# A change to a kernel

A Trainium2 kernel in raw Bass for eight cores. Each change is traced through the code before it is run; then its result is given, and at the end why.

## The inputs

From the reference program:

~~~python
kernel_name = 'mk_seq_postln_d1_jaxref_4096_a620c1'
def setup_inputs(seed: int = 0):
    np.random.seed(seed)
    _w = jnp.asarray
    def _L0_attn_setup():
        import jax, jax.numpy as jnp
        import numpy as np
        from jax import lax
        BLOCK_LEN = 128
        NEG_INF = -1000000000.0
        key = jax.random.key(seed)
        ks = jax.random.split(key, 8)
        N, L, Dm = (2, 8192, 4096)
        W, H, dh = (1024, 16, 64)
        s = lambda fan: 1.0 / np.sqrt(fan)
        return {'inputs': jax.random.normal(ks[0], (N, L, Dm), jnp.float32), 'conv_w': jax.random.normal(ks[1], (3, Dm, 3 * W), jnp.float32) * s(3 * Dm), 'conv_b': jnp.zeros((3 * W,), jnp.float32), 'wq': jax.random.normal(ks[2], (W, H, dh), jnp.float32) * s(W), 'bq': jnp.zeros((H, dh), jnp.float32), 'wk': jax.random.normal(ks[3], (W, H, dh), jnp.float32) * s(W), 'bk': jnp.zeros((H, dh), jnp.float32), 'wv': jax.random.normal(ks[4], (W, H, dh), jnp.float32) * s(W), 'bv': jnp.zeros((H, dh), jnp.float32), 'wo': jax.random.normal(ks[5], (H, dh, W), jnp.float32) * s(H * dh), 'bo': jnp.zeros((W,), jnp.float32), 'proj_w': jax.random.normal(ks[6], (W, Dm), jnp.float32) * s(W), 'proj_b': jnp.zeros((Dm,), jnp.float32)}
    _L0_attn_in = _L0_attn_setup()
    def _L0_ffn_setup():
        import jax, jax.numpy as jnp
        import numpy as np
        B, L, H, Dh, M = (4, 2048, 16, 256, 1024)
        D = H * Dh
        key = jax.random.key(seed)
        kx, ku, kd, kp = jax.random.split(key, 4)
        x = jax.random.normal(kx, (B, L, D), dtype=jnp.float32)
        up = jax.random.normal(ku, (H, Dh, M), dtype=jnp.float32)
        down = jax.random.normal(kd, (H, M, Dh), dtype=jnp.float32)
        perm = jax.random.permutation(kp, D)
        return {'x': x, 'up': up, 'down': down, 'perm': perm}
    _L0_ffn_in = _L0_ffn_setup()
    _d = {
        "L0_attn_inputs": _L0_attn_in["inputs"],
        "L0_attn_conv_w": _L0_attn_in["conv_w"],
        "L0_attn_conv_b": _L0_attn_in["conv_b"],
        "L0_attn_wq": _L0_attn_in["wq"],
        "L0_attn_bq": _L0_attn_in["bq"],
        "L0_attn_wk": _L0_attn_in["wk"],
        "L0_attn_bk": _L0_attn_in["bk"],
        "L0_attn_wv": _L0_attn_in["wv"],
        "L0_attn_bv": _L0_attn_in["bv"],
        "L0_attn_wo": _L0_attn_in["wo"],
        "L0_attn_bo": _L0_attn_in["bo"],
        "L0_attn_proj_w": _L0_attn_in["proj_w"],
        "L0_attn_proj_b": _L0_attn_in["proj_b"],
        "L0_ffn_up": _L0_ffn_in["up"],
        "L0_ffn_down": _L0_ffn_in["down"],
        "L0_ffn_perm": _L0_ffn_in["perm"],
    }
    _x0 = _d["L0_attn_inputs"]
    _d["L0_attn_inputs"] = jax.random.normal(jax.random.fold_in(jax.random.key(seed), 1), (1, 8192, 4096), dtype=_x0.dtype)
    del _x0
    return _d
~~~

## The kernel

This version passes the check below.

~~~python
import numpy as np
import ml_dtypes
import concourse.bass as bass
import concourse.mybir as mybir
from contextlib import ExitStack
from concourse.bass_utils import run_bass_kernel_spmd
F32 = mybir.dt.float32
BF16 = mybir.dt.bfloat16
I32 = mybir.dt.int32
AF = mybir.ActivationFunctionType
ALU = mybir.AluOpType
AX = mybir.AxisListType
NCORE = 8
T = 1024
D = 4096
W = 1024
H = 16
CO = 3072
NB = 8
NG = 8
GROUPS = ([(c, g) for g in range(NG) for c in (0, 1)]
          + [(c, g) for c in range(2, 22) for g in range(NG)]
          + [(22, 4), (22, 5), (23, 4), (22, 6), (23, 5), (22, 7), (23, 6), (22, 1),
             (23, 7), (22, 2), (23, 1), (22, 3), (23, 2), (22, 0), (23, 3), (23, 0)])
FIRST = {c: min(i for i, cg in enumerate(GROUPS) if cg[0] == c) for c in range(24)}
LAST = {c: max(i for i, cg in enumerate(GROUPS) if cg[0] == c) for c in range(24)}
EVAC0 = {LAST[c] + (1 if c == 22 else 2): c for c in range(23)}
EVAC1 = {LAST[c] + (3 if 0 < c < 22 else 2): c for c in range(23)}
SEMS = ['cset', 'ck', 'xst0', 'xst1', 'xst2', 'xst3', 'xst4',
        'wst0', 'wst1', 'wst2', 'wld',
        'dve_v', 'dve_t', 'dve_u', 'act_u', 'pe_u', 'act_a', 'dve_ev',
        'dve_const', 'dve_khz',
        'pe_f', 'act_f',
        'pe_sc', 'dve_red', 'act_exp', 'dve_soft', 'dve_p', 'pe_tp', 'dve_pt',
        'pe_o', 'act_o',
        'xs0', 'xs1', 'xs2', 'yst0', 'yst1', 'yst2',
        'pe_pj', 'dve_s1', 'act_sq', 'pe_st',
        'act_fq', 'pe_fm', 'pe_fe', 'dve_f', 'act_sd',
        'dve_n', 'dve_yp', 'pe_up', 'act_g', 'pe_dn', 'dve_s2', 'act_c', 'pe_s2',
        'dve_lo', 'dve_lt']
SEMS += [f'wl{n}' for n in range(9)] + [f'pwg{n}' for n in range(9)] + [f'yl{n}' for n in range(8)]
SEMS += [f'sct{n}' for n in range(8)]
TASKS = [(h, 0) for h in range(H)] + [(h, 1) for h in range(H - 1, -1, -1)]
NT = len(TASKS)
NR = 24
NW = 9
WSLOT = (5, 4, 0, 1, 2, 3, 6, 7, 8)
RELOAD = H - NW
def wslot(t):
    h, hf = TASKS[t]
    if hf and h < RELOAD:
        owner = H - 1 - (RELOAD - 1 - h)
        return WSLOT[owner % NW], (3 if owner >= NW else 2)
    return WSLOT[h % NW], (2 if h >= NW else 1)
def bf(t, o32, *shape):
    n = int(np.prod(shape))
    ap = t[:, o32:o32 + n // 2].bitcast(BF16)
    return fold(ap, shape)
def f32(t, o32, *shape):
    n = int(np.prod(shape))
    return fold(t[:, o32:o32 + n], shape)
def fold(ap, shape):
    if len(shape) == 1:
        return ap
    names = [f"d{i}" for i in range(len(shape))]
    return ap.rearrange("p (" + " ".join(names) + ") -> p " + " ".join(names),
                        **{n: s for n, s in zip(names, shape)})
class Mem:
    def __init__(self, nc, ent):
        self.nc = nc
        self.dram(nc)
        sb = lambda n, s, d: ent(nc.sbuf_tensor(n, s, d))
        self.c_ident = sb("c_ident", [128, 128], BF16)
        self.c_mask = sb("c_mask", [128, 128], BF16)
        self.c_perm = sb("c_perm", [128, 32], I32)
        self.c_convb = sb("c_convb", [128, 24], F32)
        self.c_bq = sb("c_bq", [128, 8], F32)
        self.c_bqs = sb("c_bqs", [128, 8], F32)
        self.c_bk = sb("c_bk", [128, 8], F32)
        self.c_bv = sb("c_bv", [128, 8], F32)
        self.c_bo = sb("c_bo", [128, 8], F32)
        self.c_ones = sb("c_ones", [128, 64], BF16)
        self.c_onesf = sb("c_onesf", [128, 128], F32)
        self.c_eps = sb("c_eps", [128, 1], F32)
        AR = sb("AR", [128, 52256], F32)
        AR1 = AR[:, 0:16384]
        AR2 = AR[:, 16384:32768]
        AR3 = AR[:, 32768:45056]
        SC = AR[:, 45056:49152]
        SC2 = AR[:, 49152:50720]
        self.PS = ent(nc.psum_tensor("PS", [128, 8, 512], F32))
        self.V = bf(AR, 0, 32, 4, 512)
        self.xstage5 = f32(AR, 32768, 5, 2, 2, 513)
        self.wstage = f32(AR, 45056, 3, 3, 512)
        self.U = bf(AR, 49664, 2, 4, 4, 128)
        self.Uf = bf(AR, 49664, 2, 4, 512)
        self.Uneg = bf(AR, 43264, 2, 4, 128)
        self.Unegf = bf(AR, 43264, 2, 512)
        self.tsum = f32(AR, 51712, 512)
        self.half = sb("half", [128, 512], F32)[:, :]
        self.qh = bf(AR1, 0, 8, 1024)
        self.khLz = f32(AR1, 4096, 4096)
        self.khHz = f32(AR1, 8192, 4096)
        self.khL = bf(AR1, 4096, 8, 1024)
        self.khH = bf(AR1, 8192, 8, 1024)
        self.vh = bf(AR1, 12288, 8, 1024)
        self.R = f32(AR, 0, NR, 2, 512)
        self.Wring = bf(AR, 24576, NW, 4096)
        self.Wup = bf(AR, 24576, NW, 2, 2, 1024)[:, :, 0, :, :]
        self.Wdn = bf(AR, 24576, NW, 2, 8, 256)[:, :, 1, :, :]
        self.yp = bf(AR, 45056, 4, 2, 512)
        self.hid = bf(AR, 43008, 2, 2, 8, 512)[:, :, 0, :, :]
        self.mean = f32(AR, 49168, 2, 512)
        self.rstd = f32(AR, 50192, 2, 512)
        self.sstat = bf(AR, 51216, 2, 2, 512)
        self.xstage = f32(AR, 40960, 3, 2, 513)
        self.s1 = [f32(AR, o, 2, 512) for o in (32768, 33792, 47104)]
        self.s1bf = bf(AR, 48144, 2, 2, 512)
        self.sqbf = bf(AR, 51216, 2, 2, 512)
        self.wq = bf(AR2, 0, 8, 1024)
        self.wk = bf(AR2, 4096, 8, 1024)
        self.wv = bf(AR2, 8192, 8, 1024)
        self.pwq = bf(AR2, 0, 4, 8, 1024)
        self.qkv = bf(AR3, 0, 24, 1024)
        self.o = bf(AR3, 0, 8, 1024)
        self.ao = bf(AR3, 4096, 8, 1024)
        self.wo = bf(AR, 45056, 8, 1024)
        self.pwstage = ([bf(AR, 50720 + 512 * n, 1024) for n in range(3)]
                        + [bf(AR, 40960 + 512 * n, 1024) for n in range(6)])
        self.p = [bf(SC2, 0, 8, 128), bf(self.half, 0, 8, 128)]
        self.pT4 = bf(SC2, 512, 2, 8, 128)
        self.pT2 = bf(SC2, 512, 2, 1024)
        self.nmx = f32(SC2, 1536, 8)
        self.ssum8 = f32(SC2, 1544, 8)
        self.rec8 = f32(SC2, 1552, 8)
        self.flat = self.PS[:, :, :].rearrange("p b n -> p (b n)")
        self.ptbank = self.PS[:, 4, :].bitcast(BF16)
    def dram(self, nc):
        def ein(n, s, d):
            return nc.dram_tensor(n, s, d, kind="ExternalInput")
        self.xeo = ein("xeo", [16, 128, 2, 2, 513], F32)
        self.xT = [ein(f"xT{n}", [D, 513], F32) for n in range(2)]
        self.conv_w = ein("conv_w", [24, NG, 128, 3, 512], F32)
        self.conv_b = ein("conv_b", [128, 24], F32)
        self.d_wq = ein("wq", [W, W], F32)
        self.d_wk = ein("wk", [W, W], F32)
        self.d_wv = ein("wv", [W, W], F32)
        self.d_bq = ein("bq", [128, 8], F32)
        self.d_bk = ein("bk", [128, 8], F32)
        self.d_bv = ein("bv", [128, 8], F32)
        self.d_wo = ein("wo", [W, W], F32)
        self.d_bo = ein("bo", [128, 8], F32)
        self.d_pw = ein("proj_w", [D, W], F32)
        self.d_ffn = ein("ffn", [H, 128, 4096], F32)
        self.d_perm = ein("perm", [128, 32], I32)
        self.d_mask = ein("mask", [128, 128], BF16)
        self.d_ident = ein("ident", [128, 128], BF16)
        self.out = [nc.dram_tensor(f"out{n}", [D, 512], F32, kind="ExternalOutput")
                    for n in range(2)]
        self.y = nc.dram_tensor("y", [8, 128, 2, 512], F32, kind="Internal")
    def bank(self, b):
        return self.PS[:, b, :]
    def pw(self, n):
        return self.pwq[:, n // 8, :, (n % 8) * 128:(n % 8 + 1) * 128]
    def sum1(self, p):
        if p < 16:
            return self.R[:, p, :, :]
        if p < 24:
            return self.s1[(p - 16) % 3]
        return self.R[:, 47 - p, :, :]
    def fbank(self, f):
        return (6 if f >= 24 else 0) + f % 2
    def obank(self):
        return self.PS[:, 5, :].rearrange("p (j n) -> p j n", j=4)
    def scores(self, pr):
        return self.flat[:, pr * 1024:(pr + 1) * 1024]
def qkv(half):
    return ([('q', m, half) for m in range(8)] + [('k', m, half) for m in range(8)]
            + [('v', 4 * half + b, mh) for b in range(4) for mh in range(2)])
PWORD = tuple(range(24, 32)) + tuple(range(24))
def pwbuf(n):
    return (n % 3, n // 3 + 1) if n < 16 else (3 + (n - 16) % 6, (n - 16) // 6 + 1)
def between():
    q1 = qkv(1)
    turn = [('p', n, 0) for n in range(32)]
    seq, ends = qkv(0), []
    for it in range(16):
        if it < 7:
            n = 4 if it < 3 else 3
            seq += q1[:3] + turn[:1] + q1[3:n] + turn[1:2]
            q1 = q1[n:]
        elif it == 7:
            seq += turn[:2]
        else:
            seq += turn[:2] + [('w', it - 8, 0)]
        turn = turn[2:]
        ends.append(len(seq))
    return tuple(seq + [('w', m, 1) for m in range(8)]), tuple(ends)
FILL, FEND = between()
NF = len(FILL)
FTURN = tuple(f for f, e in enumerate(FILL) if e[0] == 'p')
def tensor_prog(t, M, S):
    for i, (c, g) in enumerate(GROUPS):
        t.wait_ge(S['act_u'], i + 1)
        t.wait_ge(S['dve_u'], i + 1)
        if c < 2:
            t.wait_ge(S['dve_v'], 2 * g + 2)
        elif i == 0 or GROUPS[i - 1][0] != c:
            t.wait_ge(S['dve_ev'], 2 * (c - 1))
        for k in range(4):
            if c < 2:
                neg = M.Uneg[:, i % 2, k, :]
                parts = [(0, M.U[:, i % 2, 0, k, :]), (1, M.U[:, i % 2, 2, k, :]),
                         (1, M.U[:, i % 2, 3, k, :]), (2, M.U[:, i % 2, 2, k, :]),
                         (2, neg), (3, M.U[:, i % 2, 1, k, :])]
            else:
                parts = [(j, M.U[:, i % 2, u, k, :]) for j, u in enumerate((0, 2, 3, 1))]
            for n, (j, u) in enumerate(parts):
                again = n > 0 and parts[n - 1][0] == j
                more = n + 1 < len(parts) and parts[n + 1][0] == j
                first = i == FIRST[c] and k == 0
                mm = t.matmul(M.bank((c % 2) * 4 + j), u, M.V[:, g * 4 + k, j, :],
                              start=first and not again,
                              stop=(i == LAST[c] and k == 3 and not more))
        mm.then_inc(S['pe_u'], 1)
    def fill(f):
        kind, a, b = FILL[f]
        bank = M.fbank(f)
        if f >= 2:
            t.wait_ge(S['act_f'], f - 1)
        if f == 24:
            t.wait_ge(S['dve_ev'], 48)
        if kind in 'qkv':
            t.wait_ge(S['wld'], {'q': 16, 'k': 32, 'v': 48}[kind])
            t.wait_ge(S['dve_ev'], 48 if kind == 'v' else 46)
            for k in range(8):
                if kind == 'q':
                    l, r = M.wq[:, k, a * 128:(a + 1) * 128], M.qkv[:, k, b * 512:(b + 1) * 512]
                elif kind == 'k':
                    l, r = M.wk[:, k, a * 128:(a + 1) * 128], M.qkv[:, 8 + k, b * 512:(b + 1) * 512]
                else:
                    l, r = M.qkv[:, 16 + k, a * 128:(a + 1) * 128], M.wv[:, k, b * 512:(b + 1) * 512]
                mm = t.matmul(M.bank(bank), l, r, start=(k == 0), stop=(k == 7))
        elif kind == 'p':
            buf, use = pwbuf(a)
            t.wait_ge(S[f'pwg{buf}'], 16 * use)
            turned = M.bank(bank).bitcast(BF16)
            for k in range(8):
                mm = t.transpose(turned[:, k * 128:(k + 1) * 128],
                                 M.pwstage[buf][:, k * 128:(k + 1) * 128], M.c_ident[:, :])
        else:
            t.wait_ge(S['wld'], 64)
            t.wait_ge(S['act_o'], 16 if b else 8)
            for c in range(8):
                mm = t.matmul(M.bank(bank), M.wo[:, c, a * 128:(a + 1) * 128],
                              M.o[:, c, b * 512:(b + 1) * 512], start=(c == 0), stop=(c == 7))
        mm.then_inc(S['pe_f'], 1)
    def scores(it):
        b, hg, pr = it // 2, it % 2, it % 2
        sc8 = M.scores(pr).rearrange("p (j n) -> p j n", j=8)
        if it == 0:
            t.wait_ge(S['act_f'], 24)
            t.wait_ge(S['dve_khz'], 2)
        if it == 8:
            t.wait_ge(S['act_f'], FEND[6])
        if it >= 2:
            t.wait_ge(S['act_exp'], it - 1)
        for hl in range(8):
            h = hg * 8 + hl
            kh = M.khH if h % 2 else M.khL
            t.matmul(sc8[:, hl, :], M.qh[:, h // 2, b * 128:(b + 1) * 128],
                     kh[:, h // 2, b * 128:(b + 1) * 128],
                     start=(hl % 4 == 0), stop=False)
        for hl in range(8):
            mm = t.matmul(sc8[:, hl, :], M.c_ident[:, :], M.c_mask[:, :],
                          start=False, stop=(hl % 4 == 3))
        mm.then_inc(S['pe_sc'], 1)
    for f in range(24):
        fill(f)
    scores(0)
    for it in range(16):
        b, hg, pr = it // 2, it % 2, it % 2
        f0, f1 = 24 if it == 0 else FEND[it - 1], FEND[it]
        if it < 15:
            scores(it + 1)
        fill(f0)
        t.wait_ge(S['dve_p'], it + 1)
        if it >= 1:
            t.wait_ge(S['dve_pt'], it)
        for hl in range(8):
            mm = t.transpose(M.ptbank[:, hl * 128:(hl + 1) * 128],
                             M.p[pr][:, hl, :], M.c_ident[:, :])
        mm.then_inc(S['pe_tp'], 1)
        fill(f0 + 1)
        t.wait_ge(S['dve_pt'], it + 1)
        if it >= 1:
            t.wait_ge(S['act_o'], it)
        ob = M.obank()
        for hl in range(8):
            h = hg * 8 + hl
            off = (h % 2) * 64
            mm = t.matmul(ob[off:off + 64, hl // 2, :],
                          M.vh[:, b, h * 64:(h + 1) * 64], M.pT4[:, pr, hl, :],
                          start=True, stop=True,
                          tile_position=(0, 64) if h % 2 else None)
        mm.then_inc(S['pe_o'], 1)
        for f in range(f0 + 2, f1):
            fill(f)
    for f in range(FEND[15], NF):
        fill(f)
    def fin_mean(k, bank):
        t.wait_ge(S['act_fq'], k + 1)
        t.matmul(M.bank(bank), M.c_onesf[0:64, :], M.half[0:64, :],
                 start=True, stop=True).then_inc(S['pe_fm'], 1)
    def fin_sq(k, bank):
        if bank == 7:
            t.wait_ge(S['dve_f'], 4 * k + 1)
        t.matmul(M.bank(bank), M.c_onesf[64:128, :], M.half[64:128, :],
                 start=True, stop=True).then_inc(S['pe_fe'], 1)
    def colsums(s, q, first, last):
        for j in range(2):
            t.matmul(M.PS[0:64, 6, :], M.c_ones[:, :], s[:, j, :],
                     start=(first and j == 0), stop=(last and j == 1))
        for j in range(2):
            mm = t.matmul(M.PS[64:128, 6, :], M.c_ones[:, :], q[:, j, :],
                          start=(first and j == 0), stop=(last and j == 1),
                          tile_position=(0, 64))
        return mm
    def stats(p):
        t.wait_ge(S['act_sq'], p + 1)
        if p == 16:
            t.wait_ge(S['act_fq'], 1)
        colsums(M.s1bf[:, p % 2, :, :], M.sqbf[:, p % 2, :, :],
                p % 16 == 0, p % 16 == 15).then_inc(S['pe_st'], 1)
    t.wait_ge(S['act_f'], NF)
    t.wait_ge(S['cset'], 3)
    for i in range(64):
        hf, n = i // 32, i % 32
        if i >= 4:
            t.wait_ge(S['dve_s1'], i - 3)
        for k in range(8):
            mm = t.matmul(M.bank(i % 4), M.pw(n)[:, k, :],
                          M.ao[:, k, hf * 512:(hf + 1) * 512],
                          start=(k == 0), stop=(k == 7))
        mm.then_inc(S['pe_pj'], 1)
        if i % 2 and i >= 5:
            stats((i - 5) // 2)
        if i == 39:
            fin_mean(0, 4)
            fin_sq(0, 5)
    def up(n):
        slot, load = wslot(n)
        t.wait_ge(S[f'wl{slot}'], 16 * load)
        t.wait_ge(S['dve_yp'], n + 1)
        if n == 0:
            t.wait_ge(S['dve_s1'], 64)
        for mp in range(4):
            turn = 4 * n + mp
            if turn >= 2:
                t.wait_ge(S['act_g'], turn - 1)
            for m in range(2):
                col = (2 * mp + m) * 128
                for kc in range(2):
                    mm = t.matmul(M.bank(2 * (turn % 2) + m),
                                  M.Wup[:, slot, kc, col:col + 128], M.yp[:, n % 4, kc, :],
                                  start=(kc == 0), stop=(kc == 1))
            mm.then_inc(S['pe_up'], 1)
    def down(n):
        slot, _ = wslot(n)
        t.wait_ge(S['act_g'], 4 * n + 4)
        if n == 0:
            t.wait_ge(S['dve_f'], 3)
        else:
            t.wait_ge(S['dve_s2'], n)
        for dh in range(2):
            for mc in range(8):
                mm = t.matmul(M.bank(4 + dh), M.Wdn[:, slot, mc, dh * 128:(dh + 1) * 128],
                              M.hid[:, n % 2, mc, :], start=(mc == 0), stop=(mc == 7))
        mm.then_inc(S['pe_dn'], 1)
    def stats2(n):
        t.wait_ge(S['act_c'], n + 1)
        if n % 16 == 0:
            t.wait_ge(S['act_fq'], 2 + n // 16)
        colsums(M.sstat[:, 0, :, :], M.sstat[:, 1, :, :],
                n % 16 == 0, n % 16 == 15).then_inc(S['pe_s2'], 1)
    up(0)
    stats(30)
    stats(31)
    for n in range(NT):
        if n + 1 < NT:
            up(n + 1)
        if n == 17:
            fin_mean(2, 7)
        down(n)
        if n == 2:
            fin_sq(1, 7)
        if n == 0:
            fin_mean(1, 7)
        if n == 17:
            fin_sq(2, 7)
        if n >= 1:
            stats2(n - 1)
    stats2(NT - 1)
    t.wait_ge(S['act_g'], 4 * NT)
    fin_mean(3, 0)
    fin_sq(3, 1)
def vector_prog(v, M, S):
    xst = [S[f'xst{n}'] for n in range(5)]
    wst = [S[f'wst{n}'] for n in range(3)]
    def inputs(xg):
        v.wait_ge(xst[xg % 5], 16 * (xg // 5 + 1))
        e, o = M.xstage5[:, xg % 5, :, 0, :], M.xstage5[:, xg % 5, :, 1, :]
        e0, e1, o0, o1 = e[:, :, 0:512], e[:, :, 1:513], o[:, :, 0:512], o[:, :, 1:513]
        out = M.V[:, 2 * xg:2 * xg + 2, :, :]
        v.tensor_sub(out[:, :, 0, :], e0, e1)
        v.tensor_add(out[:, :, 1, :], o0, e1)
        v.tensor_sub(out[:, :, 2, :], e1, o0)
        v.tensor_sub(out[:, :, 3, :], o1, o0).then_inc(S['dve_v'], 1)
    nt = 0
    gathered = M.qkv.rearrange("p c (b r n) -> p c b r n", b=8, r=2)
    def half_out(c, sign, r, last_u):
        nonlocal nt
        ps = [M.bank((c % 2) * 4 + j) for j in range(4)]
        v.wait_ge(S['act_a'], c + 1)
        v.wait_ge(S['dve_u'], last_u)
        v.wait_ge(S['dve_ev'], 2 * c + r)
        v.scalar_tensor_tensor(M.tsum, ps[2], sign, M.half,
                               ALU.mult, ALU.add).then_inc(S['dve_t'], 1)
        nt += 1
        v.wait_ge(S['dve_t'], nt)
        v.tensor_add(gathered[:, c, :, r, :],
                     M.tsum.rearrange("p (b n) -> p b n", b=8),
                     ps[3 if r else 0].rearrange("p (b n) -> p b n", b=8)
                     ).then_inc(S['dve_ev'], 1)
    for i, (c, g) in enumerate(GROUPS):
        if i == 16:
            v.wait_ge(S['ck'], 128)
            v.tensor_scalar_mul(M.c_bqs[:, :], M.c_bq[:, :], 0.125).then_inc(S['dve_const'], 1)
        if c == 0:
            inputs(2 * g)
        if c == 1:
            inputs(2 * g + 1)
        w = M.wstage[:, i % 3, :, :]
        v.wait_ge(wst[i % 3], 16 * (i // 3 + 1))
        if i:
            v.wait_ge(S['dve_u'], i)
        n_out = sum(e < i for e in EVAC0) + sum(e < i for e in EVAC1)
        if n_out:
            v.wait_ge(S['dve_ev'], n_out)
        if c < 2:
            if i >= 2:
                v.wait_ge(S['pe_u'], i - 1)
            v.tensor_add(M.Uf[:, i % 2, 2, :], w[:, 0, :], w[:, 1, :]).then_inc(S['dve_u'], 1)
            continue
        v.tensor_add(M.tsum, w[:, 0, :], w[:, 1, :]).then_inc(S['dve_t'], 1)
        nt += 1
        if i >= 2:
            v.wait_ge(S['pe_u'], i - 1)
        v.wait_ge(S['dve_t'], nt)
        v.tensor_add(M.Uf[:, i % 2, 2, :], M.tsum, w[:, 2, :])
        v.tensor_sub(M.Uf[:, i % 2, 3, :], M.tsum, w[:, 2, :]).then_inc(S['dve_u'], 1)
        if i in EVAC0:
            half_out(EVAC0[i], 0.5, 0, i + 1)
        if i in EVAC1:
            half_out(EVAC1[i], -0.5, 1, i + 1)
    v.wait_ge(S['pe_u'], GROUPS.index((23, 1)) + 1)
    v.memset(M.khLz[64:128, :], 0).then_inc(S['dve_khz'], 1)
    v.wait_ge(S['pe_u'], GROUPS.index((23, 2)) + 1)
    v.memset(M.khHz[0:64, :], 0).then_inc(S['dve_khz'], 1)
    half_out(23, 0.5, 0, len(GROUPS))
    half_out(23, -0.5, 1, len(GROUPS))
    def row_max(it):
        v.wait_ge(S['pe_sc'], it + 1)
        v.reduce_max(M.nmx[:, it % 2:it % 2 + 1], M.scores(it % 2), axis=AX.X,
                     negate=True).then_inc(S['dve_red'], 1)
    row_max(0)
    for it in range(16):
        pr = it % 2
        v.wait_ge(S['act_exp'], it + 1)
        if it:
            v.wait_ge(S['dve_p'], it)
        v.reduce_sum(M.ssum8, M.p[pr], axis=AX.X).then_inc(S['dve_soft'], 1)
        v.wait_ge(S['dve_soft'], 2 * it + 1)
        v.reciprocal(M.rec8, M.ssum8).then_inc(S['dve_soft'], 1)
        v.wait_ge(S['dve_soft'], 2 * it + 2)
        v.tensor_mul(M.p[pr], M.p[pr],
                     M.rec8.unsqueeze(2).broadcast_to([128, 8, 128])).then_inc(S['dve_p'], 1)
        if it < 15:
            row_max(it + 1)
        v.wait_ge(S['pe_tp'], it + 1)
        if it >= 2:
            v.wait_ge(S['pe_o'], it - 1)
        v.tensor_copy(M.pT2[:, pr, :].bitcast(I32),
                      M.ptbank.bitcast(I32)).then_inc(S['dve_pt'], 1)
    two = lambda ap: ap.unsqueeze(1).broadcast_to([128, 2, 512])
    def fin(k, bank_m):
        mean, rstd = M.mean[:, k % 2, :], M.rstd[:, k % 2, :]
        v.wait_ge(S['pe_fm'], k + 1)
        v.tensor_copy(mean, M.bank(bank_m)).then_inc(S['dve_f'], 1)
        v.wait_ge(S['dve_f'], 4 * k + 1)
        v.tensor_mul(rstd, mean, mean).then_inc(S['dve_f'], 1)
    def fin_var(k, bank_e):
        rstd = M.rstd[:, k % 2, :]
        v.wait_ge(S['pe_fe'], k + 1)
        v.wait_ge(S['dve_f'], 4 * k + 2)
        v.tensor_sub(rstd, M.bank(bank_e), rstd).then_inc(S['dve_f'], 1)
    def fin_rstd(k):
        rstd = M.rstd[:, k % 2, :]
        v.wait_ge(S['act_sd'], k + 1)
        v.reciprocal(rstd, rstd).then_inc(S['dve_f'], 1)
    n_norm, normed = 0, {}
    def centre(n):
        nonlocal n_norm
        hf = n // 16
        r = M.R[:, n % NR, :, :]
        if n < NR:
            v.wait_ge(S['dve_s1'], 2 * (n if n < 16 else 47 - n) + 2)
        else:
            v.wait_ge(S[f'yl{n % 8}'], 16)
        v.wait_ge(S['dve_f'], 4 * hf + 4)
        v.tensor_sub(r, r, two(M.mean[:, hf, :])).then_inc(S['dve_n'], 1)
        v.wait_ge(S['dve_n'], n_norm + 1)
        v.tensor_mul(r, r, two(M.rstd[:, hf, :])).then_inc(S['dve_n'], 1)
        n_norm += 2
        normed[n] = n_norm
    def norm(n):
        if n not in normed:
            centre(n)
        if n >= 4:
            v.wait_ge(S['pe_up'], 4 * (n - 3))
        v.wait_ge(S['dve_n'], normed[n])
        v.tensor_copy(M.yp[:, n % 4, :, :], M.R[:, n % NR, :, :]).then_inc(S['dve_yp'], 1)
    def add(n):
        r = M.R[:, n % NR, :, :]
        v.wait_ge(S['pe_dn'], n + 1)
        v.wait_ge(S['dve_yp'], n + 1)
        v.tensor_add(r, M.PS[:, 4:6, :], r).then_inc(S['dve_s2'], 1)
    def lnout(u):
        hf = u // 16
        r = M.R[:, u % NR, :, :]
        v.wait_ge(S['act_c'], u + 1)
        v.wait_ge(S['dve_s2'], u + 1)
        v.wait_ge(S['dve_f'], 4 * (2 + hf) + 4)
        v.tensor_sub(r, r, two(M.mean[:, hf, :])).then_inc(S['dve_lt'], 1)
        v.wait_ge(S['dve_lt'], u + 1)
        v.tensor_mul(r, r, two(M.rstd[:, hf, :])).then_inc(S['dve_lo'], 1)
    for i in range(64):
        p, j = i // 2, i % 2
        v.wait_ge(S['pe_pj'], i + 1)
        v.wait_ge(S[f'xs{p % 3}'], 32 * (p // 3 + 1))
        dst = M.sum1(p)[:, j, :]
        if j == 0 and 19 <= p < 24:
            v.wait_ge(S[f'yst{(p - 16) % 3}'], 16 * ((p - 16) // 3))
            v.wait_ge(S['act_sq'], p - 2)
        v.scalar_tensor_tensor(dst, M.bank(i % 4), M.xstage[:, p % 3, j, 512:513],
                               M.xstage[:, p % 3, j, 0:512],
                               ALU.add, ALU.add).then_inc(S['dve_s1'], 1)
        if i == 42:
            fin(0, 4)
            fin_var(0, 5)
        if i == 46:
            fin_rstd(0)
        if i in (50, 54, 58):
            norm((i - 50) // 4)
    for n in range(NT):
        if n == 17:
            fin(2, 7)
            fin_var(2, 7)
        add(n)
        if n == 18:
            fin_rstd(2)
        if n + 3 < NT:
            norm(n + 3)
        if n == 1:
            fin(1, 7)
        if n == 2:
            fin_var(1, 7)
        if n == 4:
            fin_rstd(1)
        if 5 <= n < 13:
            centre(n + 11)
        if n >= 19:
            lnout(n - 19)
    lnout(13)
    lnout(14)
    fin(3, 0)
    fin_var(3, 1)
    lnout(15)
    fin_rstd(3)
    for u in range(16, NT):
        lnout(u)
def scalar_prog(s, M, S):
    wst = [S[f'wst{n}'] for n in range(3)]
    def half(c):
        s.wait_ge(S['pe_u'], LAST[c] + 1)
        if c == 0:
            s.wait_ge(S['ck'], 128)
        if c >= 1:
            s.wait_ge(S['dve_ev'], 2 * c)
        s.activation(M.half, M.bank((c % 2) * 4 + 1), AF.Identity,
                     bias=M.c_convb[:, c:c + 1], scale=0.5).then_inc(S['act_a'], 1)
    for i, (c, g) in enumerate(GROUPS):
        s.wait_ge(wst[i % 3], 16 * (i // 3 + 1))
        if i >= 2:
            s.wait_ge(S['pe_u'], i - 1)
        if c < 2:
            s.activation(M.Unegf[:, i % 2, :], M.wstage[:, i % 3, 2, :], AF.Identity, scale=-1.0)
            s.activation(M.Uf[:, i % 2, 3, :], M.wstage[:, i % 3, 2, :], AF.Identity)
        s.activation(M.Uf[:, i % 2, 0:2, :], M.wstage[:, i % 3, 0:2, :],
                     AF.Identity).then_inc(S['act_u'], 1)
        if i in EVAC0:
            half(EVAC0[i])
    half(23)
    s.wait_ge(S['dve_const'], 1)
    def fill(f):
        kind, a, b = FILL[f]
        bk, cols = M.bank(M.fbank(f)), slice(b * 512, (b + 1) * 512)
        s.wait_ge(S['pe_f'], f + 1)
        if kind == 'q':
            op = s.activation(M.qh[:, a, cols], bk, AF.Identity,
                              bias=M.c_bqs[:, a:a + 1], scale=0.125)
        elif kind == 'k':
            s.activation(M.khL[0:64, a, cols], bk[0:64, :], AF.Identity,
                         bias=M.c_bk[0:64, a:a + 1])
            op = s.activation(M.khH[64:128, a, cols], bk[64:128, :], AF.Identity,
                              bias=M.c_bk[64:128, a:a + 1])
        elif kind == 'v':
            op = s.activation(M.vh[:, a, cols], bk, AF.Identity)
        elif kind == 'p':
            op = s.activation(M.pw(PWORD[a]), bk.bitcast(BF16).rearrange("p (k n) -> p k n", k=8),
                              AF.Identity)
        else:
            op = s.activation(M.ao[:, a, cols], bk, AF.Identity, bias=M.c_bo[:, a:a + 1])
        op.then_inc(S['act_f'], 1)
    def exp(it):
        s.wait_ge(S['dve_red'], it + 1)
        if it >= 2:
            s.wait_ge(S['pe_tp'], it - 1)
        s.activation(M.p[it % 2].rearrange("p a b -> p (a b)"), M.scores(it % 2),
                     AF.Exp, bias=M.nmx[:, it % 2:it % 2 + 1]).then_inc(S['act_exp'], 1)
    for f in range(24):
        fill(f)
    exp(0)
    for it in range(16):
        b, hg = it // 2, it % 2
        f0, f1 = 24 if it == 0 else FEND[it - 1], FEND[it]
        fill(f0)
        if it < 15:
            exp(it + 1)
        fill(f0 + 1)
        s.wait_ge(S['pe_o'], it + 1)
        for j in range(hg * 4, hg * 4 + 4):
            op = s.activation(M.o[:, j, b * 128:(b + 1) * 128], M.obank()[:, j % 4, :],
                              AF.Identity, bias=M.c_bv[:, j:j + 1])
        op.then_inc(S['act_o'], 1)
        for f in range(f0 + 2, f1):
            fill(f)
    for f in range(FEND[15], NF):
        fill(f)
    def fin_copy(k):
        if k < 2:
            s.wait_ge(S['pe_st'], 16 * (k + 1))
        else:
            s.wait_ge(S['pe_s2'], 16 * (k - 1))
        if k >= 1:
            s.wait_ge(S['pe_fe'], k)
        s.activation(M.half, M.bank(6), AF.Identity,
                     scale=1.0 / (64 * D)).then_inc(S['act_fq'], 1)
    def fin_sqrt(k):
        rstd = M.rstd[:, k % 2, :]
        s.wait_ge(S['dve_f'], 4 * k + 3)
        s.activation(rstd, rstd, AF.Sqrt, bias=M.c_eps[:, :]).then_inc(S['act_sd'], 1)
    for p in range(32):
        s.wait_ge(S['dve_s1'], 2 * p + 2)
        if p >= 2:
            s.wait_ge(S['pe_st'], p - 1)
        src = M.sum1(p)
        s.activation(M.s1bf[:, p % 2, :, :], src, AF.Identity)
        s.activation(M.sqbf[:, p % 2, :, :], src,
                     AF.Square).then_inc(S['act_sq'], 1)
        if p == 16:
            fin_copy(0)
        if p == 21:
            fin_sqrt(0)
    def gelu(n):
        for mp in range(4):
            s.wait_ge(S['pe_up'], 4 * n + mp + 1)
            if n >= 2:
                s.wait_ge(S['pe_dn'], n - 1)
            s.activation(M.hid[:, n % 2, 2 * mp:2 * mp + 2, :],
                         M.PS[:, 2 * (mp % 2):2 * (mp % 2) + 2, :],
                         AF.Gelu).then_inc(S['act_g'], 1)
    gelu(0)
    fin_copy(1)
    gelu(1)
    for n in range(NT):
        if n == 16:
            fin_copy(2)
        if n + 2 < NT:
            gelu(n + 2)
        if n == 3:
            fin_sqrt(1)
        if n == 17:
            fin_sqrt(2)
        s.wait_ge(S['dve_s2'], n + 1)
        if n >= 1:
            s.wait_ge(S['pe_s2'], n)
        s.activation(M.sstat[:, 0, :, :], M.R[:, n % NR, :, :], AF.Identity)
        s.activation(M.sstat[:, 1, :, :], M.R[:, n % NR, :, :],
                     AF.Square).then_inc(S['act_c'], 1)
    fin_copy(3)
    fin_sqrt(3)
def gpsimd_prog(g, M, S):
    g.memset(M.c_ones[:, :], 1.0).then_inc(S['cset'], 1)
    g.memset(M.c_onesf[:, :], 1.0).then_inc(S['cset'], 1)
    g.memset(M.c_eps[:, :], 1e-5).then_inc(S['cset'], 1)
    for dst, src in [(M.c_ident, M.d_ident), (M.c_mask, M.d_mask),
                     (M.c_perm, M.d_perm), (M.c_convb, M.conv_b), (M.c_bq, M.d_bq),
                     (M.c_bk, M.d_bk), (M.c_bv, M.d_bv), (M.c_bo, M.d_bo)]:
        g.dma_start(dst[:, :], src[:, :]).then_inc(S['ck'], 16)
    wmat = lambda d: d.ap().rearrange("(c p) m -> p c m", p=128)
    for n, (dst, src) in enumerate([(M.wq, M.d_wq), (M.wk, M.d_wk), (M.wv, M.d_wv)]):
        g.wait_ge(S['pe_u'], GROUPS.index((23, 4 + n)) + 1)
        if n:
            g.wait_ge(S['wld'], 16 * n)
        g.dma_start(dst, wmat(src)).then_inc(S['wld'], 16)
    rows = lambda n: bass.IndirectOffsetOnAxis(ap=M.c_perm[:, n:n + 1], axis=0)
    def residual(p):
        hf = p // 16
        if p >= 3:
            g.wait_ge(S['dve_s1'], 2 * (p - 2))
        for j in range(2):
            g.indirect_dma_start(M.xstage[:, p % 3, j, :], None, M.xT[hf][:, :],
                                 rows(2 * (p % 16) + j)).then_inc(S[f'xs{p % 3}'], 16)
    def turn(n):
        buf, use = pwbuf(n)
        if n >= 22:
            g.wait_ge(S['pe_f'], FTURN[n - 6] + 1)
        elif n >= 16:
            g.wait_ge(S['pe_f'], FEND[6])
        elif n >= 3:
            g.wait_ge(S['pe_f'], FTURN[n - 3] + 1)
        g.indirect_dma_start(M.pwstage[buf], None, M.d_pw[:, :],
                             rows(PWORD[n])).then_inc(S[f'pwg{buf}'], 16)
    g.wait_ge(S['dve_ev'], 48)
    g.wait_ge(S['wld'], 48)
    g.dma_start(M.wo, wmat(M.d_wo)).then_inc(S['wld'], 16)
    for n in range(32):
        turn(n)
    g.wait_ge(S['pe_f'], FTURN[31] + 1)
    for p in range(3):
        residual(p)
    def weights(n):
        slot, _ = wslot(n)
        g.dma_start(M.Wring[:, slot, :], M.d_ffn[TASKS[n][0], :, :]).then_inc(S[f'wl{slot}'], 16)
    def scatter(u):
        h, hf = TASKS[u]
        g.wait_ge(S['dve_lo'], u + 1)
        if u >= 8:
            g.wait_ge(S[f'sct{u % 8}'], 32 * (u // 8))
        for j in range(2):
            g.indirect_dma_start(
                M.out[hf][:, :],
                bass.IndirectOffsetOnAxis(ap=M.c_perm[:, 2 * h + j:2 * h + j + 1], axis=0),
                M.R[:, u % NR, j, :], None).then_inc(S[f'sct{u % 8}'], 16)
    for p in range(3, 32):
        residual(p)
        if p == 6:
            g.wait_ge(S['pe_f'], NF)
            weights(0)
        if p == 31:
            for n in range(3):
                g.wait_ge(S[f'yst{n}'], 16 * (2 if n == 2 else 3))
            g.wait_ge(S['act_sq'], 24)
            weights(1)
    g.wait_ge(S['pe_pj'], 56)
    weights(2)
    weights(3)
    g.wait_ge(S['pe_pj'], 64)
    for n in range(4, 8):
        weights(n)
    g.wait_ge(S['dve_s1'], 64)
    weights(8)
    for n in range(NT):
        g.wait_ge(S['pe_dn'], n + 1)
        if n + NW < H:
            weights(n + NW)
        if n >= 16 and n - 16 < RELOAD:
            weights(n + NW)
        if n >= 19:
            scatter(n - 19)
    for u in range(13, NT):
        scatter(u)
    for n in range(8):
        g.wait_ge(S[f'sct{n}'], 32 * 4)
def sync_prog(y, M, S):
    xst = [S[f'xst{n}'] for n in range(5)]
    wst = [S[f'wst{n}'] for n in range(3)]
    def inputs(xg):
        if xg >= 5:
            y.wait_ge(S['dve_v'], xg - 4)
        y.dma_start(M.xstage5[:, xg % 5, :, :, :], M.xeo[xg, :, :, :, :]).then_inc(xst[xg % 5], 16)
    for i, (c, g) in enumerate(GROUPS):
        if c < 2:
            inputs(2 * g + c)
        if i >= 3:
            y.wait_ge(S['act_u'], i - 2)
            y.wait_ge(S['dve_u'], i - 2)
        y.dma_start(M.wstage[:, i % 3, :, :], M.conv_w[c, g, :, :, :]).then_inc(wst[i % 3], 16)
    for p in range(16, 24):
        n = (p - 16) % 3
        y.wait_ge(S['dve_s1'], 2 * p + 2)
        y.dma_start(M.y[p - 16, :, :, :], M.s1[n]).then_inc(S[f'yst{n}'], 16)
    for n in range(3):
        y.wait_ge(S[f'yst{n}'], 16 * (2 if n == 2 else 3))
    for n in range(NR, NT):
        y.wait_ge(S[f'sct{n - NR}'], 32)
        y.dma_start(M.R[:, n % NR, :, :],
                    M.y[TASKS[n][0], :, :, :]).then_inc(S[f'yl{n % 8}'], 16)
def build_nc():
    nc = bass.Bass("TRN2", target_bir_lowering=False)
    es = ExitStack()
    M = Mem(nc, es.enter_context)
    S = {n: es.enter_context(nc.semaphore(n)) for n in SEMS}
    with nc.Block() as block:
        @block.tensor
        def _(t):
            tensor_prog(t, M, S)
        @block.vector
        def _(v):
            vector_prog(v, M, S)
        @block.scalar
        def _(s):
            scalar_prog(s, M, S)
        @block.gpsimd
        def _(g):
            gpsimd_prog(g, M, S)
        @block.sync
        def _(y):
            sync_prog(y, M, S)
    return nc
def kernel(**inputs):
    x = np.ascontiguousarray(
        np.asarray(inputs["L0_attn_inputs"], np.float32).reshape(8192, D))
    gpad = np.zeros((8320, D), np.float32)
    gpad[1:8193] = x
    tok = np.arange(T).reshape(NB, 64, 2).transpose(0, 2, 1).reshape(-1)
    order = tok[:128]
    causal = order[:, None] >= order[None, :]
    mask = np.where(causal, np.float32(0.0), np.float32(-1e9))
    ident = np.eye(128, dtype=ml_dtypes.bfloat16)
    def get(n, *shape):
        return np.asarray(inputs["L0_" + n], np.float32).reshape(*shape)
    def cols(n, c):
        return np.ascontiguousarray(get(n, c, 128).T)
    common = {
        "conv_w": np.ascontiguousarray(
            get("attn_conv_w", 3, NG, 4, 128, 24, 128)[[0, 2, 1]]
            .transpose(4, 1, 3, 0, 2, 5)).reshape(24, NG, 128, 3, 512),
        "conv_b": cols("attn_conv_b", 24),
        "wq": np.ascontiguousarray(get("attn_wq", W, W)),
        "wk": np.ascontiguousarray(get("attn_wk", W, W)),
        "wv": np.ascontiguousarray(get("attn_wv", W, W)),
        "bq": cols("attn_bq", 8),
        "bk": cols("attn_bk", 8),
        "bv": cols("attn_bv", 8),
        "wo": np.ascontiguousarray(get("attn_wo", W, W)),
        "bo": cols("attn_bo", 8),
        "proj_w": np.ascontiguousarray(get("attn_proj_w", W, D).T),
        "ffn": np.ascontiguousarray(np.concatenate(
            [get("ffn_up", H, 2, 128, 1024).transpose(0, 2, 1, 3).reshape(H, 128, 2048),
             get("ffn_down", H, 8, 128, 256).transpose(0, 2, 1, 3).reshape(H, 128, 2048)],
            axis=2)),
        "perm": np.ascontiguousarray(np.asarray(inputs["L0_ffn_perm"], np.int32).reshape(32, 128).T),
        "mask": mask.astype(ml_dtypes.bfloat16),
        "ident": ident,
    }
    in_maps = []
    for c in range(NCORE):
        m = dict(common)
        xc = gpad[c * T:c * T + 1026].reshape(513, 2, 16, 2, 128)
        m["xeo"] = np.ascontiguousarray(xc.transpose(2, 4, 3, 1, 0))
        for n in range(2):
            xt = x[c * T + tok[n * 512:(n + 1) * 512]].T
            m[f"xT{n}"] = np.ascontiguousarray(
                np.concatenate([xt, get("attn_proj_b", D, 1)], axis=1))
        in_maps.append(m)
    nc = build_nc()
    res = run_bass_kernel_spmd(nc, in_maps, core_ids=list(range(NCORE)))
    full = np.empty((8192, D), np.float32)
    for c in range(NCORE):
        for n in range(2):
            full[c * T + tok[n * 512:(n + 1) * 512]] = res.results[c][f"out{n}"].T
    return full.reshape(1, 8192, D)
~~~

## The check

Each version is built for the chip and then run in the instruction-level simulator with its race detector on. The run must end, and the outputs must be finite and agree with the reference within bounds. A version can fail by a data race, a semaphore race, a deadlock, NaN or inf, wrong values, a read of memory that it has not written, or a refusal by the build. The simulator fills memory that was never written with NaN and refuses most reads of bytes that still belong to an earlier tile. The race detector takes semaphore waits and drains, with what follows from them, as order. Queue order serves between TensorE's matmuls and transposes, except in the row-tile case below; on another engine it does not order a compute instruction's write after an earlier compute instruction's read, whatever the distance. It also counts as data races, when nothing orders them, two engines on one PSUM bank and 32-partition quadrant, reads included; two matmuls from different row tiles of one tiling mode into one bank and quadrant; and two Pool instructions in which different Q7 cores both read or both write the same 16 partitions, the cores being counted from each operand's start partition. A wait on an engine's compute instruction covers its earlier compute instructions. Most reads of SBUF or PSUM bytes last written under another tensor's name are refused, padding included.

## Change 1, to the kernel above

~~~diff
--- before.py
+++ after.py
@@ -182,6 +182,7 @@
     return (n % 3, n // 3 + 1) if n < 16 else (3 + (n - 16) % 6, (n - 16) // 6 + 1)
 def between():
     q1 = qkv(1)
+    q1 = [e for m in range(8) for e in (q1[m], q1[8 + m])] + q1[16:]
     turn = [('p', n, 0) for n in range(32)]
     seq, ends = qkv(0), []
     for it in range(16):
@@ -192,12 +193,13 @@
         elif it == 7:
             seq += turn[:2]
         else:
-            seq += turn[:2] + [('w', it - 8, 0)]
+            seq += turn[:1] + [('w', it - 8, 0)] + turn[1:2]
         turn = turn[2:]
         ends.append(len(seq))
     return tuple(seq + [('w', m, 1) for m in range(8)]), tuple(ends)
 FILL, FEND = between()
 NF = len(FILL)
+FQK1 = max(f for f, e in enumerate(FILL) if e[0] in 'qk') + 1
 FTURN = tuple(f for f, e in enumerate(FILL) if e[0] == 'p')
 def tensor_prog(t, M, S):
     for i, (c, g) in enumerate(GROUPS):
@@ -259,10 +261,10 @@
         b, hg, pr = it // 2, it % 2, it % 2
         sc8 = M.scores(pr).rearrange("p (j n) -> p j n", j=8)
         if it == 0:
-            t.wait_ge(S['act_f'], 24)
+            t.wait_ge(S['act_f'], 16)
             t.wait_ge(S['dve_khz'], 2)
         if it == 8:
-            t.wait_ge(S['act_f'], FEND[6])
+            t.wait_ge(S['act_f'], FQK1)
         if it >= 2:
             t.wait_ge(S['act_exp'], it - 1)
         for hl in range(8):
@@ -276,13 +278,16 @@
                           start=False, stop=(hl % 4 == 3))
         mm.then_inc(S['pe_sc'], 1)
     for f in range(24):
+        if f == 20:
+            scores(0)
+        if f == 22:
+            scores(1)
         fill(f)
-    scores(0)
     for it in range(16):
         b, hg, pr = it // 2, it % 2, it % 2
         f0, f1 = 24 if it == 0 else FEND[it - 1], FEND[it]
-        if it < 15:
-            scores(it + 1)
+        if it < 14:
+            scores(it + 2)
         fill(f0)
         t.wait_ge(S['dve_p'], it + 1)
         if it >= 1:
@@ -293,6 +298,10 @@
         mm.then_inc(S['pe_tp'], 1)
         fill(f0 + 1)
         t.wait_ge(S['dve_pt'], it + 1)
+        if it == 0:
+            t.wait_ge(S['act_f'], 24)
+        if it == 8:
+            t.wait_ge(S['act_f'], FEND[6])
         if it >= 1:
             t.wait_ge(S['act_o'], it)
         ob = M.obank()
@@ -474,6 +483,7 @@
         v.reduce_max(M.nmx[:, it % 2:it % 2 + 1], M.scores(it % 2), axis=AX.X,
                      negate=True).then_inc(S['dve_red'], 1)
     row_max(0)
+    row_max(1)
     for it in range(16):
         pr = it % 2
         v.wait_ge(S['act_exp'], it + 1)
@@ -485,8 +495,8 @@
         v.wait_ge(S['dve_soft'], 2 * it + 2)
         v.tensor_mul(M.p[pr], M.p[pr],
                      M.rec8.unsqueeze(2).broadcast_to([128, 8, 128])).then_inc(S['dve_p'], 1)
-        if it < 15:
-            row_max(it + 1)
+        if it < 14:
+            row_max(it + 2)
         v.wait_ge(S['pe_tp'], it + 1)
         if it >= 2:
             v.wait_ge(S['pe_o'], it - 1)
@@ -639,14 +649,15 @@
         s.activation(M.p[it % 2].rearrange("p a b -> p (a b)"), M.scores(it % 2),
                      AF.Exp, bias=M.nmx[:, it % 2:it % 2 + 1]).then_inc(S['act_exp'], 1)
     for f in range(24):
+        if f == 22:
+            exp(0)
         fill(f)
-    exp(0)
     for it in range(16):
         b, hg = it // 2, it % 2
         f0, f1 = 24 if it == 0 else FEND[it - 1], FEND[it]
-        fill(f0)
         if it < 15:
             exp(it + 1)
+        fill(f0)
         fill(f0 + 1)
         s.wait_ge(S['pe_o'], it + 1)
         for j in range(hg * 4, hg * 4 + 4):
~~~

### Trace

1. The hunks in order.
 - `between()`: reorders the second-half q/k fills, interleaving q and k per m. In turns 8 to 15 it puts the `w` entry between the two `p` entries. FILL and FTURN shift with it.
 - `FQK1`: a new constant, one past the last q or k entry of FILL.
 - `scores`: the wait at it 0 falls from act_f 24 to 16, and at it 8 from FEND[6] to FQK1.
 - Tensor fill loop: `scores(0)` goes before `fill(20)` and `scores(1)` before `fill(22)`. The loop then issues `scores(it + 2)`. PSUM banks 0 to 3 and pe_sc.
 - Tensor AV step: new act_f waits at it 0 (24) and it 8 (FEND[6]).
 - Vector: `row_max(1)` up front, then `row_max(it + 2)`. nmx columns, dve_red.
 - Scalar: `exp(0)` before `fill(22)`, and `exp(it + 1)` ahead of `fill(f0)`.

2. FILL order and FQK1. q1 holds 8 q and 8 k, then 8 v. Turns 0 to 2 take four each (12 q/k). Turn 3 takes three (15). Turn 4 takes the last k first, then two v; turns 5 and 6 take six v. So FQK1 = FEND[3] + 1. Could `scores(8)` wait for something PE issues only later? It is now issued at it 6, before fill FEND[5]; all fills below FEND[5] are already issued, and FQK1 lies below that. ACT reaches that fill in its own turn 4, which needs only earlier PE work. No cycle there.

3. The `w` move. In turn 8 the list is p, w, p, so `fill(f0 + 1)` is the w with b = 0 and waits for wld 64 and act_o 8. act_o 8 is raised by ACT at the end of turn 7's copies, whose pe_o 8 came from PE turn 7. Nothing in it depends on turn 8. FTURN is computed from FILL, so the Pool `turn` waits follow the new positions. Pwstage buffers 3 to 8 lie over the v part of qkv, and `turn(16)` still waits for pe_f FEND[6], after the last v fill. That place holds.

4. The operands of early scores. `scores(0)` reads qh and khL/khH of the first half. The first 16 FILL entries are 8 q and 8 k of half 0, each raising act_f once, so act_f 16 means those SBUF bytes are written. dve_khz 2 covers the zeroed halves. SBUF data is in order for act_f 16. The v data is needed only by the AV step, where act_f 24 now stands.

5. The PSUM side of the same move. `M.scores(0)` is flat columns 0 to 1023, which is banks 0 and 1. `scores(1)` is banks 2 and 3. The fills go to `(6 if f >= 24 else 0) + f % 2`, a line the diff does not alter: for f below 24 that is also banks 0 and 1. Question: what separates `scores(0)` from the fills around it?

 Trip f = 18: bank 0, `t.wait_ge(S['act_f'], 17)`. Trip f = 19: bank 1, wait for act_f 18, which means fills 0 to 17 are copied out. Then f = 20: `scores(0)` comes first. Its waits are act_f 16, already passed, and dve_khz 2. `scores` has a further wait on act_exp only for it 2 and up.

 So nothing says that ACT has copied fill 18 out of bank 0 or fill 19 out of bank 1 (they need act_f 19 and 20). The first matmul of `scores(0)` has `start=True` for hl 0 in bank 0, and hl 4 in bank 1. It writes over all quadrants of those banks while ACT's `s.activation(M.vh[:, a, cols], bk, AF.Identity)` for f = 18 and 19 may still be reading, or may not have started. Fill 19's copy in particular waits for pe_f 20, raised by fill 19's last matmul, directly in front of the score matmuls on PE. PE queue order makes the score matmuls follow fill 19's matmuls; it says nothing about ACT. In the old code the wait for act_f 24 closed exactly this.

6. The other side. After `scores(0)`, `fill(20)` waits for act_f 19 and `fill(21)` for act_f 20, then each writes bank 0 and 1 with `start=(k == 0)`. Readers of the scores are DVE's `row_max(0)`, which waits for pe_sc 1 and reads both banks, and ACT's `exp(0)`, which waits for dve_red 1. Does any wait of fills 20 or 21 name dve_red or act_exp? Their waits are act_f, wld and dve_ev. None does.

 So PE writes bank 0 for fill 20 with no order against the `reduce_max`. The Trainium skill's PSUM page says that a TensorE write and a VectorE access to one bank and quadrant in the same cycle raise a collision error, and advises guarding by bank and quadrant.

 ACT's `exp(0)` sits after its fills 20 and 21, whose copies need pe_f 21 and 22. Therefore `exp(0)` always reads banks 0 and 1 after fills 20 and 21 have replaced the scores. The values of iteration 0 are wrong on every schedule. Fill 22 (bank 0) waits for act_f 21 and fill 23 (bank 1) for act_f 22. Fill 23's wait needs ACT's fill 21 only, which precedes `exp(0)`, so these two writes are unordered against `exp(0)` as well.

7. Does something stop the run before that? `scores(0)` needs dve_khz 2; DVE raises it after pe_u counts that PE has already made. Fills 16 and up need dve_ev 48, which DVE and ACT reach with no score. `row_max(0)` and `row_max(1)` need pe_sc 1 and 2, issued before fill 20 and before fill 22. ACT's `exp(0)` before its fill 22 needs only dve_red 1. PE's fills 22 and 23 need act_f 21 and 22, which ACT reaches before `exp(0)`. At it 0, `scores(2)` needs act_exp 1, already on its way. No deadlock there.

8. The later pipeline. In a middle trip, it 5: `scores(7)` waits for act_exp 6, that is `exp(5)`, so banks 2 and 3 are free; DVE's read of them came before `exp(5)` through dve_red. `row_max(7)` writes nmx column 1 after DVE's wait for act_exp 6. ACT's `exp(6)` writes p[0] after pe_tp 5, and `exp` needs dve_red 7, raised at it 4. Last trips: `scores(15)` at it 13, `row_max(15)` at it 13, `exp(15)` at it 14. Fills from 24 use banks 6 and 7, apart from scores. This part closes; the fault lies only at the head.

9. Other counters: act_f, pe_sc, dve_red and act_exp each have a single engine raising them in order, so no semaphore race shows. No operand changes its memory or engine, so the build has nothing new to refuse.

10. Weighing. The unordered PE writes to banks 0 and 1 against ACT's copies of fills 18 and 19, and against DVE's `row_max(0)`, are in the code on every schedule, and the race detector counts them. They are met at `scores(0)`, long before an output can be compared. The wrong softmax of iteration 0 comes behind. The forecast is a data race on PSUM banks 0 and 1.

Verdict before the run: it fails with a data race (chance of passing: 2 in 100).

### Result

The version failed with a data race.

~~~text
PsumBankConflict: PSUM bank conflict (core 0): Activation READ(PS) and the earlier PE WRITE(PS) both use PSUM bank 0, partitions 0-31, and nothing orders them: the earlier instruction is PE instruction #3372 and engine Activation is only synchronized with PE instructions through #3352.
Prior Instruction I-3911 :  PE Matmult out=[dt.float32@PS_set+384:[[4096, 128], [1, 128]]] in=[dt.bfloat16@c_mask_set:[[128, 128], [1, 128]], dt.bfloat16@c_ident_set:[[128, 128], [1, 128]]] start_tensor_calc=False stop_tensor_calc=True tile_size=(128, 128) tile_position=(0, 0) 
Current Instruction I-11024 : ACT Activation out=[dt.bfloat16@AR_set+25600:[[104512, 128], [1, 512]]] in=[dt.float32@PS_set:[[4096, 128], [1, 512]], 0, 1, 0] func=ActivationFunctionType.Identity  update:S[act_f]++1
~~~

## Trying a fix

Step 5 found this fault. Activation's write at `AR` +25600 is `vh[:, 1, 0:512]`, so its bank 0 read is fill 18's copy, synchronized through PE #3352. PE #3372 is `scores(0)`'s mask matmul for `hl` 3, twenty matmuls later. Step 6's overwrites share the bank choice.

~~~diff
--- before.py
+++ after.py
@@ -170,5 +170,5 @@
         return self.R[:, 47 - p, :, :]
     def fbank(self, f):
-        return (6 if f >= 24 else 0) + f % 2
+        return (6 if f >= 16 else 0) + f % 2
     def obank(self):
         return self.PS[:, 5, :].rearrange("p (j n) -> p j n", j=4)
~~~

Fills 16 to 23 move to banks 6 and 7 on both engines. Banks 0 and 1 then last hold fills 14 and 15, whose copies `act_f` 16 covers, and no fill overwrites the scores. The new risk is convolution chunk 23 in banks 6 and 7, but every v fill waits for `dve_ev` 48. Fill 24 still waits for `act_f` 23. The earlier exponentials and row maxima could hide a second fault; their counts and buffers appear to close. Chance of passing: 93 in 100.

The patched version passed the check.

The run confirms that the patched version passes with change 1's whole order kept; it was not run on a chip. The patch cures the fault: fills 16 to 23 and the scores no longer share a bank, so both the reported pair and the overwriting by fills 20 and 21 are gone. It adds no wait and gives up no line of the change. The one line serves both engines, since PE and ACT both call `fbank`.

## Why change 1 failed

The rule that decides the case is the check's own: two engines on one PSUM bank and quadrant need an order. The Trainium skill's PSUM page asks for the same guard by bank and quadrant. Before the change, `scores(0)` stood after all 24 fills and behind `act_f` 24, which covered every copy.

The result on a chip would be wrong too: that page describes a hardware error and wrong data, and by the code fills 20 and 21 replace the scores before `exp(0)` reads them.

The trace in hindsight. Step 5 decided it: it asked what separates `scores(0)` from fills 18 and 19 in banks 0 and 1, and found only `act_f` 16 and `dve_khz` 2. The bank 1 pair with fill 19 is not in the message and was not run separately.

Step 6's second fault, `exp(0)` reading banks that fills 20 and 21 have overwritten, was not run to a result. It is absent in the patched version, where those fills use banks 6 and 7.

The pass supports steps 2, 3, 7 and 8 in the simulator: the reordered FILL, the moved `w` entries, no deadlock, and the later pipeline.

To carry over. When score matmuls are moved ahead among fills and their wait on the copies is lowered, list the banks of both and check that the new count, or another wait, covers the copy-out of every fill already issued into those banks, and that no later fill reuses them before the scores are read.
